# A change to a kernel

A Trainium2 kernel in raw Bass. Each change is traced through the code before it is run; then its result is given, and at the end why.

## The inputs

From the reference program:

~~~python
kernel_name = 'mk_early_fusion_embed_d2_tok_img768_r4_f64e65'
~~~

The reference program's inputs, by name, type and shape:

~~~text
x: float32 [8, 2, 128, 128]
x_txt: int32 [8, 128]
mask_BS_i2_0: int32 [8, 128]
L0_tok_proj_w: float32 [192, 512]
L0_tok_proj_b: float32 [192]
L0_tok_pos_emb: float32 [1, 64, 192]
L0_txt_token_table: float32 [8000, 192]
L0_txt_segm_table: float32 [3, 192]
L0_attn_W_biv: float32 [192, 192]
L0_attn_b_biv: float32 [192]
L0_attn_W_decay: float32 [1, 192]
L0_attn_b_decay: float32 [1]
L0_attn_W_in: float32 [192, 192]
L0_attn_b_in: float32 [192]
L0_ffn_router_w: float32 [192, 8]
L0_ffn_router_b: float32 [8]
L0_ffn_w1: float32 [8, 192, 288]
L0_ffn_b1: float32 [8, 288]
L0_ffn_w2: float32 [8, 288, 192]
L0_ffn_b2: float32 [8, 192]
L1_attn_qkv_w: float32 [576, 192]
L1_attn_proj_w: float32 [192, 192]
L1_attn_proj_b: float32 [192]
L1_ffn_ln_gamma: float32 [192]
L1_ffn_ln_beta: float32 [192]
L1_ffn_router_w: float32 [192, 8]
L1_ffn_w1: float32 [8, 192, 768]
L1_ffn_w2: float32 [8, 768, 192]
~~~

## The kernel

This version passes the check below. Parts that the changes do not touch are left out, as marked.

~~~python
from contextlib import ExitStack
import numpy as np
import concourse.bass as bass
from concourse import mybir
F32 = mybir.dt.float32
BF16 = mybir.dt.bfloat16
I32 = mybir.dt.int32
U32 = mybir.dt.uint32
ALU = mybir.AluOpType
ACT = mybir.ActivationFunctionType
AX = mybir.AxisListType.X
P = 128
B, NPATCH, NTXT, D = 8, 64, 128, 192
T = NPATCH + NTXT
NTOK = B * T
NJ = NTOK // P
NPJ = B * NPATCH // P
KC = 96
NK = D // KC
PD = 512
VOCAB, NSEG = 8000, 3
NB = D // 3
NCH = 4
NE = 8
TOPK = 2
NA = TOPK * NJ
NT = NTOK * TOPK // P + NE - 1
HID0, HID1 = 288, 768
HC0, HC1 = 96, 128
NK3 = D // 64
HALF1 = HID1 // 2
W1R = NK3 * HALF1
NH, HD = 12, 16
ROWS = NTOK + P
NPAD = 8
OROWS = NTOK + NPAD * P
EPS = 1e-5
TCH = 64
NCHUNK = T // TCH
PBLK = (8,) * 7
PAIRS = sum(PBLK)
PAIR0 = T - 2 * PAIRS
# ... lines 43 to 48 stand in the diff
MAGIC = 1.5 * 2.0 ** 23
C_ID, C_IOTA, C_MASK = 0, P, 2 * P
KV = KC + KC // HD
C_THR = C_MASK + KV
C_RST = C_THR + NJ
C_TOK = C_RST + NE * NJ
C_PAD = C_TOK + NA
C_PADQ = C_PAD + 1
C_EPS, C_HPI, C_PART, C_MAGIC = C_PADQ + 32, C_PADQ + 33, C_PADQ + 34, C_PADQ + 35
C_EPS2 = C_MAGIC + 2
C_TOK1 = C_EPS2 + 1
C_LAND = C_TOK1 + NA
C_PAD1 = C_LAND + 32
# ... lines 62 to 68 stand in the diff
DL = D + NE
WKV = D + DL
def build(nc, x, out):
    ctx = ExitStack()
    with ctx:
        def sb(name, shape, dt=F32):
            return ctx.enter_context(nc.sbuf_tensor(name, shape, dt))
        def sem(name):
            return ctx.enter_context(nc.semaphore(name))
        class Chain:
            def __init__(self, eng, s):
                self.eng, self.sem, self.n = eng, s, 0
            def __call__(self, ins):
                self.n += 1
                ins.then_inc(self.sem, 1)
                self.eng.wait_ge(self.sem, self.n)
        DX = D + 64
        D2 = DX + TOPK
        xd = [nc.dram_tensor(f"xn_rows{l}", [ROWS, w], F32, kind="Internal").ap() for l, w in enumerate((D, D2))]
        ybuf = nc.dram_tensor("expert_rows", [NT * P, D], F32, kind="Internal").ap()
        con = sb("con", [P, NCONST])
        ident = con[:, C_ID:C_ID + P]
        iota = con[:, C_IOTA:C_IOTA + P]
        sinpos = sb("sinpos", [P, D])
        segid = sb("segid", [NSEG, 2])
        bp = sb("bp", [P, 2, D])
        h = sb("h", [P, NJ, D])
        xn = sb("xn", [P, NJ, D])
        a1 = sb("a1", [P, NJ, D])
        xT = sb("xT", [P, NK, NTOK])
        st = sb("st", [P, NJ, 6])
        mv = sb("mv", [P, NJ, 2])
        std = sb("std", [P, NJ])
        rstd = sb("rstd", [P, NJ])
        nmr = sb("nmr", [P, NJ])
        ids = sb("ids", [P, B], I32)
        ids2 = sb("ids2", [P, B], I32)
        segt = sb("segt", [NSEG, D])
        wst = sb("wst", [KC + 1, NK, 4, P])
        rw0 = sb("rw0", [KC + 1, NK, NE])
# ... lines 109 to 135 left out
        slf = sb("slf", [P, 4, NA])
        sli = sb("sli", [P, 3, NA], I32)
        iotab = sb("iotab", [P, P], BF16)
        colb = sb("colb", [P, NA], BF16)
        tileb = sb("tileb", [P, NA], BF16)
# ... lines 141 to 194 left out
        comp = [of_pairs(a1f, sum(PBLK[:b]), n) for b, n in enumerate(PBLK[:6])]
# ... lines 196 to 229 left out
        oneA = reg3[:, 0:NA * P // 2].bitcast(BF16).rearrange("p (a r) -> p a r", a=NA)
# ... lines 231 to 235 left out
        oneT = reg3[:, NA * P // 2:NA * (P + 32) // 2].bitcast(BF16).rearrange("p (a q) -> p a q", a=NA)
        oneB = a1[:, :, :].rearrange("p j n -> p (j n)")[:, 0:NA * NV * 16].bitcast(BF16).rearrange(
            "p (a v q) -> p a v q", a=NA, v=NV)
# ... lines 239 to 245 left out
        ys = a1[:, 0:YRING, :]
        NPAIR = NJ // 2
        NBP = B // 2
        psum = ctx.enter_context(nc.psum_tensor("bank", [P, 8 * 512], F32))
        bank = [psum[:, 512 * i:512 * (i + 1)] for i in range(8)]
        two_banks = [psum[:, 1024 * i:1024 * (i + 1)].rearrange("p (s c) -> p s c", s=2) for i in range(4)]
        ld_con = sem("ld_con"); ld_con1 = sem("ld_con1"); ld_segid = sem("ld_segid"); warm_ready = sem("warm_ready"); ld_lab = sem("ld_lab"); ld_ids = sem("ld_ids"); ld_seg = sem("ld_seg")
        ld_patch = sem("ld_patch"); ld_half = [sem(f"ld_half{q}") for q in range(2)]
        ld_pos = sem("ld_pos"); ld_sin = sem("ld_sin"); ld_wst = sem("ld_wst")
        ld_ffn0 = sem("ld_ffn0"); ld_attn = sem("ld_attn"); ld_ffn1 = sem("ld_ffn1"); ld_rt = sem("ld_rt")
        zero_ready = sem("zero_ready"); zero_done = sem("zero_done");
        ids_ready = sem("ids_ready"); ohl_ready = sem("ohl_ready")
        gath = [sem(f"gath{q}") for q in range(4)]
        patch_mm = sem("patch_mm"); seg_mm = sem("seg_mm"); tok_mm = sem("tok_mm")
        ones_ready = sem("ones_ready")
        dve_self = sem("dve_self"); act_self = sem("act_self"); pool_self = sem("pool_self")
        scan_self = [sem("scan_self_a"), sem("scan_self_b")]
        ring_ready = sem("ring_ready"); hist_copied = sem("hist_copied")
        term_ready = sem("term_ready"); pair_mm = sem("pair_mm"); pair_ready = sem("pair_ready")
        odd_ready = sem("odd_ready"); odd_mult = sem("odd_mult")
        var_ready = sem("var_ready"); std_ready = sem("std_ready"); rstd_ready = sem("rstd_ready")
        xn_ready = sem("xn_ready"); xn5_ready = sem("xn5_ready")
        xt_psum = sem("xt_psum"); xT_ready = sem("xT_ready")
        h_ready = sem("h_ready")
        proj_mm = sem("proj_mm"); ev_act = sem("ev_act"); ev_dve = sem("ev_dve")
        sq_ready = sem("sq_ready"); th2_ready = sem("th2_ready"); th_ready = sem("th_ready")
        rk_ready = sem("rk_ready"); turns_ready = sem("turns_ready"); y_ready = sem("y_ready")
        trig_ready = sem("trig_ready"); seg_ev = sem("seg_ev")
        m_ready = sem("m_ready"); cs_ready = sem("cs_ready"); w2_ready = sem("w2_ready"); rd_ready = sem("rd_ready"); neg_ready = sem("neg_ready"); twice_ready = sem("twice_ready")
        q0_ready = sem("q0_ready"); v_ready = sem("v_ready"); vv_ready = sem("vv_ready"); qk_ready = sem("qk_ready")
        sqv_ready = sem("sqv_ready"); asm_mm = sem("asm_mm"); sin_ready = sem("sin_ready"); ld_idw = sem("ld_idw"); base_ready = sem("base_ready"); off_ev = sem("off_ev"); diag_ev = sem("diag_ev"); ev_biv = sem("ev_biv")
        back_mm = sem("back_mm")
        xd_written = sem("xd_written")
        sums_mm = sem("sums_mm"); rsum_ready = sem("rsum_ready"); h_added = sem("h_added"); lg_mm = sem("lg_mm"); ex_in = sem("ex_in"); ex_out = sem("ex_out"); msk_ready = sem("msk_ready")
        rank_mm = sem("rank_mm"); oneB_ready = sem("oneB_ready"); one_ready = sem("one_ready")
        gate_ready = sem("gate_ready")
        slot_ready = sem("slot_ready"); oneP_ready = sem("oneP_ready"); oneS_ready = sem("oneS_ready")
        inv_mm = sem("inv_mm")
        route_done = sem("route_done"); land_ready = sem("land_ready"); turn_come = sem("turn_come")
        xs_ready = [sem(f"xs_ready{s}") for s in range(RING)]
        scat = [sem(f"scat{s}") for s in range(YRING)]
        tx_mm = sem("tx_mm"); tx_ev = sem("tx_ev"); g1_mm = sem("g1_mm"); act_done = sem("act_done")
# ... lines 288 to 294 stand in the diff
        st_mm = sem("st_mm"); st_ev = sem("st_ev"); nd_mm = sem("nd_mm"); att_ready = sem("att_ready")
        at_mm = sem("at_mm"); at_ev = sem("at_ev")
        res_done = sem("res_done"); l3_ev = sem("l3_ev")
        pr_mm = sem("pr_mm"); stored = sem("stored")
        block = ctx.enter_context(nc.Block())
        SLOTS = 32
        NGRP = T // SLOTS
        ring = [bank[2 + b][:, :].rearrange("p (t a c) -> p t a c", a=NCH, c=4) for b in range(2)]
        def slot(i):
            g, s = divmod((i - 1) % (2 * SLOTS), SLOTS)
            return ring[g][:, s]
        LG_BANK = 6
        X_BANKS = (0, 2)
        Y_BANKS = ((6, 7), (0, 1))
        TB = (0, 1, 4, 5)
        ND_BANK = [(6, 7), (6, 7), (6, 7), (2, 3)]
        PR_BANK = [(6, 7), (6, 7), (6, 7), (4, 5)]
        Q_PAIRS = ((0, 2), (2, 2), (4, 1), (5, 1))
        NAACT, NAP = 10, (13, 12)
        biv0 = psum[:, 2 * 512:2 * 512 + 3 * U].rearrange("p (c a t) -> p c a t", c=3, a=NCH)
        dec0 = psum[:, 4 * 512 + 3 * U:6 * 512].rearrange("p (a t) -> p a t", a=NCH)
        inj0 = psum[:, 4 * 512:4 * 512 + 3 * U].rearrange("p (c a t) -> p c a t", c=3, a=NCH)
        BIV_BANK, DEC_BANK, INJ_BANK = (6, 7, 0), 1, (4, 5, 6)
        RECIP_AT = 18
        XT_BASE = {1: 0, 2: NPAIR, 3: NPAIR + 2}
        def trio(i):
            return [i, NPJ + 2 * i, NPJ + 2 * i + 1]
        GROUPS = {1: [list(range(4 * g, 4 * g + 4)) for g in range(3)],
                  2: [list(range(NPJ)), list(range(NPJ, NJ))]}
        ORDER = [j for i in range(NBP) for j in trio(i)]
        GROUPS[3] = [ORDER[2 * n:2 * n + 2] for n in range(NPAIR)]
        LN_BASE = {1: 0, 2: 3, 3: 5, 4: 5 + NPAIR}
        GROUPS[4] = [trio(i) for i in range(NBP)]
        def ln_sem(n, g):
            return LN_BASE[n] + g + 1
        def ln_cols(n, g):
            if n == 2:
                return slice(GROUPS[2][g][0], GROUPS[2][g][-1] + 1)
            m = len(GROUPS[n][0])
            return slice(m * g, m * g + m)
# ... lines 335 to 343 left out
        def theta2(ns, eng, link, c):
            S = sets[c]
            eng.wait_ge(sq_ready, c + 1)
            link(ns.tensor_tensor(S.th[:, 0], S.sq[:, 0], S.sq[:, 1], ALU.add))
            ns.tensor_tensor(S.th[:, 0], S.th[:, 0], S.sq[:, 2], ALU.add).then_inc(th2_ready, 1)
        def squares_of(act, c):
            nc.scalar.activation(sets[c].sq, chunk(biv, c) if c else biv0, ACT.Square).then_inc(sq_ready, 1)
        def theta_of(act, c):
            S = sets[c]
            act.wait_ge(th2_ready, c + 1)
            nc.scalar.activation(S.th[:, 1], S.th[:, 0], ACT.Sqrt, scale=0.25).then_inc(th_ready, 1)
        def root_of(act, c):
            act.wait_ge(twice_ready, 1)
            nc.scalar.activation(sets[c].rd[:, 0], chunk(dec, c), ACT.Sqrt).then_inc(rd_ready, 1)
        def turns_of(act, link, c):
            S = sets[c]
            act.wait_ge(th_ready, c + 1)
            link(nc.scalar.activation(S.yy[:, 0], S.th[:, 1], ACT.Identity, bias=con[:, C_MAGIC:C_MAGIC + 1],
                                      scale=float(1.0 / np.pi)))
            link(nc.scalar.activation(S.yy[:, 0], S.yy[:, 0], ACT.Identity, bias=con[:, C_MAGIC + 1:C_MAGIC + 2]))
            nc.scalar.activation(S.nn[:, 0], S.yy[:, 0], ACT.Copy, scale=-C1)
            nc.scalar.activation(S.nn[:, 1], S.yy[:, 0], ACT.Copy, scale=-C2).then_inc(turns_ready, 1)
        def trig_of(act, link, c):
            sine_of(act, c)
            cosine_of(act, link, c)
        def sine_of(act, c):
            S = sets[c]
            act.wait_ge(y_ready, c + 1)
            nc.scalar.activation(S.trig[:, 0], S.yy[:, 0], ACT.Sin).then_inc(sin_ready, 1)
        def cosine_of(act, link, c):
            S = sets[c]
            link(nc.scalar.activation(S.trig[:, 1], S.yy[:, 0], ACT.Abs))
            nc.scalar.activation(S.trig[:, 2], S.trig[:, 1], ACT.Sin, bias=con[:, C_HPI:C_HPI + 1],
                                 scale=-1.0).then_inc(trig_ready, 1)
        def recip_of(dve, V, link, c):
            S = sets[c]
            dve.wait_ge(th_ready, c + 1)
            link(V.tensor_scalar(S.rk[:, 0], S.th[:, 1], 2.0, 1e-8, ALU.mult, ALU.max))
            V.reciprocal(S.rk[:, 0], S.rk[:, 0]).then_inc(rk_ready, 1)
        def turns(l, i, ring):
# ... lines 384 to 390 stand in the diff
            for q in range(2):
                ts = slice(q * PD // 2, (q + 1) * PD // 2)
                sp.dma_start(patchT[:, :, ts], x["patchT"].rearrange("(k p) t -> p k t", p=P)[:, :, ts]
                             ).then_inc(ld_half[q], 16)
            sp.dma_start(bp[0:NPATCH, 0, :], x["pos"]).then_inc(ld_pos, 16)
            sp.dma_start(bp[NPATCH:P, 0, :], x["pos"]).then_inc(ld_pos, 16)
            sp.dma_start(bp[:, 1, :], x["projb"].partition_broadcast(P)).then_inc(ld_pos, 16)
            sp.dma_start(con[:, 0:NCON0], x["consts"][:, 0:NCON0]).then_inc(ld_con, 16)
            for k in range(NK):
                sp.dma_start(wst[0:KC, k, :, :], x["wst"][k * KC:(k + 1) * KC, :, :]).then_inc(ld_wst, 16)
            sp.dma_start(wst[KC:KC + 1, 1, :, :], x["wst_b"]).then_inc(ld_wst, 16)
            sp.wait_ge(gath[1], 32)
            sp.dma_start(con[:, NCON0:NCONST], x["consts"][:, NCON0:NCONST]).then_inc(ld_con1, 16)
            for k in range(NK):
                rows = slice(k * KC, (k + 1) * KC)
                sp.dma_start(rw0[0:KC, k, :], x["rw0"][rows, :]).then_inc(ld_rt, 16)
                sp.dma_start(rw1[0:KC, k, :], x["rw1"][rows, :]).then_inc(ld_rt, 16)
                sp.dma_start(prw[0:KC, k, 0:D], x["prT"][rows, :]).then_inc(ld_attn, 16)
            sp.dma_start(rw0[KC:KC + 1, 1, :], x["rb0"]).then_inc(ld_rt, 16)
            sp.dma_start(idw, x["idw"].rearrange("p (c w) -> p c w", c=3)).then_inc(ld_idw, 16)
            sp.dma_start(gb[:, :, :], x["gb"]).then_inc(ld_rt, 16)
            sp.dma_start(gb2[:, :, :], x["gb2"]).then_inc(ld_rt, 16)
            sp.dma_start(prw[KC:KC + 1, 1, 0:D], x["prb"]).then_inc(ld_attn, 16)
            sp.wait_ge(xn_ready, NJ)
            sp.wait_ge(zero_ready, 1)
            sp.dma_start(xd[0][NTOK:ROWS, :], zero).then_inc(zero_done, 16)
            sp.dma_start(xd[1][NTOK:ROWS, 0:D], zero).then_inc(zero_done, 16)
            sp.dma_start(xd[1][NTOK:ROWS, D:D2], zero[:, 0:D2 - D]).then_inc(zero_done, 16)
            sp.dma_start(out[NTOK:NTOK + P, :], zero).then_inc(zero_done, 16)
            for e in range(NE):
                sp.dma_start(w1a[0:KC, e, :, :], x["w1a"][e].rearrange("(k p) f -> p k f", p=KC)).then_inc(ld_ffn0, 16)
                sp.dma_start(w2a[0:KC, e, :, :], x["w2a"][e].rearrange("(c p) n -> p c n", p=KC)).then_inc(ld_ffn0, 16)
            sp.dma_start(w1a[KC:KC + 1, :, 1, :], x["b1a"].rearrange("(a e) f -> a e f", a=1)).then_inc(ld_ffn0, 16)
            sp.dma_start(w2a[KC:KC + 1, :, 2, :], x["b2a"].rearrange("(a e) n -> a e n", a=1)).then_inc(ld_ffn0, 16)
            for g in range(3):
                js = slice(4 * g, 4 * g + 4)
                sp.wait_ge(xn_ready, NJ + 4 * g + 4)
                sp.dma_start(tok_rows(xd[0])[:, js, :], xn[:, js, :]).then_inc(xd_written, 16)
            sp.dma_start(qkvw[:, 0, :], x["qkvT"][0:P, :]).then_inc(ld_attn, 16)
            sp.dma_start(qkvw[:, 1, :], x["qkvT"][D - P:D, :]).then_inc(ld_attn, 16)
# ... lines 431 to 433 left out
            for i in range(NT):
                sp.wait_ge(y_ev, i + 1)
                sp.dma_start(ybuf[i * P:(i + 1) * P, :], ys[:, i % YRING, :]).then_inc(y_st[i % YRING], 16)
# ... lines 437 to 460 left out
            wait_results(sp, scat)
        @block.gpsimd
        def _(pool):
# ... lines 464 to 512 left out
            for b, n in enumerate(PBLK):
                i0 = PAIR0 + 2 * sum(PBLK[:b])
                first, second = Mt[:, i0:i0 + 2 * n:2], Mt[:, i0 + 1:i0 + 2 * n:2]
                pool.wait_ge(m_ready, (i0 + 2 * n - 1) // TCH + 1)
                if b == 0:
                    pool.wait_ge(ev_act, 8)
                if b >= 2:
                    pool.wait_ge(pair_mm, b - 1)
                for k in range(3):
                    for r in range(3):
                        ins = nc.gpsimd.tensor_tensor(term[b % 2][k][:, 0:n, :, r, :],
                                                      second[:, :, :, r, k:k + 1].to_broadcast([P, n, NCH, 4]),
                                                      first[:, :, :, k, :], ALU.mult)
                    ins.then_inc(term_ready, 1)
            for first, end in zip(ODD, ODD[1:]):
                n, i0, i1 = end - first, PAIR0 + 2 * first, PAIR0 + 2 * end
                pool.wait_ge(hist_copied, (i1 - 2 - 1) // SLOTS + 1)
                for r in range(3):
                    ins = G.tensor_tensor(podd[:, 0:n, :, r, :], Mt[:, i0:i1:2, :, r, :], hist[:, i0:i1:2], ALU.mult)
                link(ins)
                link(G.tensor_tensor(podd[:, 0:n, :, :, 0:2], podd[:, 0:n, :, :, 0:2], podd[:, 0:n, :, :, 2:4], ALU.add))
                link(G.tensor_tensor(hist[:, i0 + 1:i1:2, :, 0:3], podd[:, 0:n, :, :, 0], podd[:, 0:n, :, :, 1], ALU.add))
            pool.sem_inc(odd_ready, 1)
            def route_share(l):
                G = nc.gpsimd
                pool.wait_ge(slot_ready, l + 1)
                for a in range(NAACT, NAP[l]):
                    G.tensor_scalar(oneA[:, a, :], iotab[:, :], slf[:, 2, a:a + 1], None,
                                    ALU.is_equal).then_inc(oneP_ready, 1)
            def gather(l, i):
                if i >= RING:
                    pool.wait_ge(tx_ev if l else tx_mm, l * NT + i - RING + 1)
                pool.indirect_dma_start(xs[:, i % RING, 0:(D, D2)[l]], None, xd[l],
                                        bass.IndirectOffsetOnAxis(ap=idxs[:, i:i + 1], axis=0)
                                        ).then_inc(xs_ready[i % RING], 16)
            def rows_written(l):
                pool.wait_ge(xd_written, 16 * (3, 16)[l])
                pool.wait_ge(zero_done, 16 * 4)
                pool.wait_ge(route_done, l + 1)
            def first_dma():
                rows_written(0)
                for i in range(NT):
                    gather(0, i)
# ... lines 556 to 575 stand in the diff
                ahead = RING + 2
                for i in range(ahead):
                    gather(1, i)
                pool.wait_ge(stored, 32)
                pool.wait_ge(land_ready, 1)
                for i in range(NT):
                    if i + ahead < NT:
                        gather(1, i + ahead)
                    write(i)
            route_share(0)
            first_dma()
            wait_results(pool, y_st)
            results_back(0)
            link(nc.gpsimd.memset(vb[:, :, KC:KV], 1.0))
            results_back(1)
            nc.gpsimd.memset(attT[KC:KC + 1, 1, :], 1.0).then_inc(att_ones, 1)
            for n in range(2, NPAIR):
                results_back(n)
            for i in range(NBP):
                c = slice(3 * i, 3 * i + 3)
                pool.wait_ge(rstd_ready, ln_sem(4, i))
                link(nc.gpsimd.tensor_scalar(onep[:, c], rs2[:, 0, c], 1.0, None, ALU.add))
                pool.wait_ge(xn5_ready, 3 * i + 3)
                for n, j in enumerate(trio(i)):
                    q = 3 * i + n
                    ins = nc.gpsimd.tensor_scalar(h[:, j, :], h[:, j, :], onep[:, q:q + 1], nm2[:, 0, q:q + 1],
                                                  ALU.mult, ALU.add)
                ins.then_inc(res_done, 1)
            route_share(1)
            second_dma()
        @block.scalar
        def _(act):
            link = Chain(act, act_self)
            act.dma_start(ids[:, :], x["ids"]).then_inc(ld_ids, 16)
            act.dma_start(lab, x["labels"].partition_broadcast(NSEG)).then_inc(ld_lab, 16)
            act.dma_start(segid[:, :], x["consts"][0:NSEG, C_PART:C_PART + 2]).then_inc(ld_segid, 16)
            act.dma_start(segt[:, :], x["segm"]).then_inc(ld_seg, 16)
            act.dma_start(sinpos[:, :], x["sinpos"]).then_inc(ld_sin, 16)
            act.wait_ge(ld_con, 16)
            link(nc.scalar.activation(std[:, 0:1], con[:, C_EPS:C_EPS + 1], ACT.Sqrt))
            def ln_std(n, g):
                m = ln_sem(n, g)
                js = ln_cols(n, g)
                act.wait_ge(var_ready, m)
                if n == 4:
                    nc.scalar.activation(sd2[:, 1, js], mv[:, js, 1], ACT.Sqrt, bias=con[:, C_EPS2:C_EPS2 + 1],
                                         scale=1.0 + EPS)
                nc.scalar.activation(sd2[:, 0, js] if n == 4 else std[:, js], mv[:, js, 1], ACT.Sqrt,
                                     bias=con[:, C_EPS:C_EPS + 1]).then_inc(std_ready, 1)
            def ln_norm(n, g, src):
                act.wait_ge(rstd_ready, ln_sem(n, g))
                if n == 2 and g == 0:
                    for i in range(4):
                        last = nc.scalar.activation(nmr[:, i:i + 1], mv[:, i, 0:1], ACT.Identity, scale=rstd[:, i:i + 1])
                    link(last)
                    link(nc.scalar.activation(nmr[:, 0:4], nmr[:, 0:4], ACT.Copy, scale=-1.0))
                for j, i in zip(GROUPS[n][g], range(NJ)[ln_cols(n, g)]):
                    nc.scalar.activation(xn[:, i, :], src[:, j, :], ACT.Identity,
                                         bias=nmr[:, i:i + 1], scale=rstd[:, i:i + 1]).then_inc(xn_ready, 1)
            ln_std(1, 0)
# ... lines 636 to 649 left out
            def xt_evac(q):
                act.wait_ge(xt_psum, q + 1)
                col = 256 * (q % NPAIR)
                nc.scalar.activation(xT[0:KC, :, col:col + 256],
                                     bank[q % 2][0:KC, :].rearrange("p (k t) -> p k t", k=NK),
                                     ACT.Copy).then_inc(xT_ready, 1)
# ... lines 656 to 761 left out
            xt_evac(NPAIR)
            xt_evac(NPAIR + 1)
# ... lines 764 to 784 left out
            def experts(l, func, hid):
                def nonlin(i, p):
                    act.wait_ge(g1_mm, l * NT + i + 1)
# ... lines 788 to 800 left out
                def copy_w2(i, p, e):
                    if i >= 2:
                        act.wait_ge(g2_mm, l * NT + i - 1)
# ... lines 804 to 816 left out
                for i in range(NT):
                    if l and i + 2 < NT:
                        e = copy_w1(i + 2, i % 2)
                    if i + 1 < NT:
                        nonlin(i + 1, (i + 1) % 2)
                    if l and i + 2 < NT:
# ... lines 823 to 834 left out
            def xt3_evac(q):
                act.wait_ge(xt_psum, XT_BASE[3] + q + 1)
                nc.scalar.activation(xT3[:, q, :], bank[q % 2][:, 0:3 * P], ACT.Copy).then_inc(xT_ready, 1)
# ... lines 838 to 895 left out
        def _(dve):
# ... lines 897 to 935 left out
            def xt_evac_pair(n, q):
                dve.wait_ge(xt_psum, XT_BASE[n] + q + 1)
                V.tensor_copy(xT[0:KC, :, 256 * q:256 * q + 256],
                              bank[q % 2][0:KC, :].rearrange("p (k t) -> p k t", k=NK)).then_inc(xT_ready, 1)
# ... lines 940 to 971 left out
            V.tensor_copy(colb[:, :], con[:, C_TOK:C_TOK + NA])
# ... lines 973 to 1028 left out
            def pair_steps(b):
                dve.wait_ge(pair_ready, b + 1)
                for i in range(PBLK[b]):
                    p = sum(PBLK[:b]) + i
# ... lines 1033 to 1085 left out
            def route(l):
# ... lines 1087 to 1167 left out
                bq = [P, NA, 32]
# ... lines 1169 to 1173 left out
                for a in range(NAP[l], NA):
# ... lines 1175 to 1194 left out
                    dve.sem_inc(route_done, 1)
                    V.tensor_scalar(sel[:, 1, :], slot_v, float(NTOK + 1), None, ALU.is_ge)
                    link(V.tensor_scalar(sel[:, 0, :], slot_v, float(NTOK + 1), None, ALU.is_lt))
                    link(V.scalar_tensor_tensor(out=pad, in0=slot_v, scalar=0.0, in1=con[:, C_PAD1:C_PAD1 + 32],
                                                op0=ALU.is_equal, op1=ALU.mult))
                    link(V.tensor_tensor(idx2[:, :], idxs[:, :], pad, ALU.add))
                    same = etf[:, 1, 1:32]
                    link(V.tensor_tensor(same, etf[:, 0, 1:32], etf[:, 0, 0:31], ALU.is_equal))
                    link(V.scalar_tensor_tensor(out=same, in0=etf[:, 0, 1:32], scalar=float(NE), in1=same,
                                                op0=ALU.is_ge, op1=ALU.max))
                    V.scalar_tensor_tensor(out=land[:, 1:32], in0=same, scalar=-16.0, in1=con[0:1, C_LAND + 1:C_LAND + 32],
                                           op0=ALU.mult, op1=ALU.add).then_inc(land_ready, 1)
            def experts(l, hid, hc):
                nhc = hid // hc
                def evac_x(i, p):
                    dve.wait_ge(tx_mm, l * NT + i + 1)
                    if l == 0:
                        src = bank[p][:, 0:2 * P].rearrange("p (k t) -> p k t", k=NK)
                        V.tensor_copy(xTs[0:KC, p, :, :], src[0:KC]).then_inc(tx_ev, 1)
                    else:
                        dst = xT64[:, p, :, :].rearrange("p k (s t) -> p k s t", s=2)
                        src = two_banks[X_BANKS[i == 1]]
                        row = xs[:, i % RING, DX:D2]
                        link(V.tensor_tensor(gs[:, i:i + 1], row[:, 0:1], sel[:, 0, i:i + 1], ALU.mult))
                        V.scalar_tensor_tensor(out=gs[:, i:i + 1], in0=row[:, 1:2], scalar=sel[:, 1, i:i + 1],
                                               in1=gs[:, i:i + 1], op0=ALU.mult, op1=ALU.add)
                        for k in range(NK3):
                            ins = V.tensor_scalar(dst[:, k], src[:, :, 64 * k:64 * k + 64], gb2[:, 0, k:k + 1],
                                                  gb2[:, 1, k:k + 1], ALU.mult, ALU.add)
                        ins.then_inc(tx_ev, 1)
                def copy_w(i, p):
                    e = dve.value_load(et[0:1, i:i + 1], min_val=0, max_val=NE - 1)
                    V.tensor_copy(w1r[:, p, 0:W1R // 2],
                                  w1b.rearrange("p e f -> p (e f)")[:, bass.ds(e * W1R, W1R // 2)]
                                  ).then_inc(w1r_dve, 1)
                def evac_h(i, p):
                    dve.wait_ge(th_mm, l * NT + i + 1)
                    V.tensor_copy(hTs[0:hc, p, 0:nhc * P], bank[4 + p][0:hc, 0:nhc * P]).then_inc(th_ev, 1)
                def evac_y(i):
# ... lines 1234 to 1240 stand in the diff
                        y0, y1 = (bank[b][:, 0:D] for b in Y_BANKS[i == NT - 1])
                        link(V.tensor_scalar(ys[:, s, :], y0, gs[:, i:i + 1], None, ALU.mult))
                        V.scalar_tensor_tensor(out=ys[:, s, :], in0=y1, scalar=gs[:, i:i + 1],
                                               in1=ys[:, s, :], op0=ALU.mult, op1=ALU.add).then_inc(y_ev, 1)
                if l:
                    dve.wait_ge(ld_ffn1, 16 * 4 * NE)
                for p in range(2):
                    if l:
                        copy_w(p, p)
                    evac_x(p, p)
                if l == 0:
                    evac_x(2, 0)
                    for i in range(NT):
                        if i + 3 < NT:
                            evac_x(i + 3, (i + 1) % 2)
                        evac_h(i, i % 2)
                        if i >= 1:
                            evac_y(i - 1)
                    evac_y(NT - 1)
                    return
                for i in range(NT):
                    if i + 2 < NT:
                        evac_x(i + 2, i % 2)
                        copy_w(i + 2, i % 2)
                    evac_y(i)
            route(0)
            V.memset(hTs[KC:KC + 1, :, 0:3 * P], 1.0)
            experts(0, HID0, HC0)
            V.tensor_scalar(xTs[0:KC, 0, 0, :], con[0:KC, C_ONE:C_ONE + P], gb[:, 1, 0:1], None, ALU.mult)
            V.tensor_scalar(xTs[0:KC, 0, 1, :], con[0:KC, C_ONE:C_ONE + P], gb[:, 1, 1:2], None, ALU.mult)
            for k in range(NK):
                V.tensor_scalar(xTs[0:KC, 1, k, :], con[0:KC, C_ONE:C_ONE + P], gb[:, 2, k:k + 1], None, ALU.mult)
                V.tensor_scalar(rwg[:, k, :], rw1[0:KC, k, :], gb[:, 0, k:k + 1], None, ALU.mult)
            dve.wait_ge(ld_attn, 16 * 8)
            for v in range(3):
                ins = V.tensor_scalar(qkvw[:, v, 3 * D:3 * D + NE], qkvw[:, v, 3 * D:3 * D + NE],
                                      qkvw[:, v, WQ - 1:WQ], None, ALU.mult)
            ins.then_inc(bb_ready, 1)
            V.tensor_copy(colb[:, :], con[:, C_TOK1:C_TOK1 + NA])
            dve.wait_ge(bias_mm, 1)
            V.tensor_copy(rsum[:, :, :], bank[7][:, 0:2 * NE].rearrange("p (v e) -> p v e", v=2))
# ... lines 1282 to 1288 stand in the diff
                        ins = V.scalar_tensor_tensor(out=h[:, j, :], in0=y[:, q, :], scalar=gate[:, k, j:j + 1],
                                                     in1=h[:, j, :], op0=ALU.mult, op1=ALU.add)
                    link(ins)
                ln_start(3, n, h)
            def k_evac(n):
                dve.wait_ge(kv_mm, n + 1)
                V.tensor_scalar(kb[:, 2 * n:2 * n + 2, :], two_banks[1][:, :, 0:D],
                                0.0, float(HD) ** -0.5, ALU.max, ALU.add).then_inc(k_ev, 1)
            def q_evac(c):
                first, r = Q_PAIRS[c]
                dve.wait_ge(q_mm, c + 1)
                qv = qT[:, :, 256 * first:256 * (first + r)].rearrange("p m (r a t) -> p m r a t", r=r, a=2)
                for a in range(2):
                    V.tensor_scalar(qv[:, :, :, a],
                                    bank[4 + a][0:KC, 0:2 * r * P].rearrange("p (m r t) -> p m r t", m=2, r=r),
                                    0.0, float(HD) ** -0.5, ALU.max, ALU.add).then_inc(q_ev, 1)
            def state(i):
                dve.wait_ge(st_mm, i + 1)
                if i >= 2:
                    dve.wait_ge(nd_mm, i - 1)
                for a in range(2):
                    ins = V.tensor_tensor(kvm[:, i % 2, 2 * a:2 * a + 2],
                                          bank[4 + a][0:KC, 0:2 * KV].rearrange("p (g n) -> p g n", g=NK),
                                          con[0:KC, C_MASK:C_MASK + KV].unsqueeze(1).to_broadcast([KC, NK, KV]),
                                          ALU.mult)
                ins.then_inc(st_ev, 1)
            def ratio(i):
                dve.wait_ge(nd_mm, i + 1)
                b0, b1 = (bank[n] for n in ND_BANK[i])
                txt = b0[:, 0:4 * KV].rearrange("p (a n) -> p a n", a=4)
                pat = b1[:, 0:2 * KV].rearrange("p (a n) -> p a n", a=2)
                hg = KC // HD
                zz = z[:, :, :].rearrange("p j (a n) -> p (j a) n", n=hg)
                V.tensor_scalar(zz[:, 2:6], txt[:, :, KC:KV], 1e-6, None, ALU.add)
                link(V.tensor_scalar(zz[:, 0:2], pat[:, :, KC:KV], 1e-6, None, ALU.add))
                link(V.reciprocal(z[:, :, :], z[:, :, :]))
                t = 3 * i
                for lo, n, ps, dst in ((0, 2, pat, att[:, t:t + 1, :]), (2, 4, txt, att[:, t + 1:t + 3, :])):
                    V.tensor_tensor(dst.rearrange("p j (a n e) -> p (j a) n e", n=hg, e=HD),
                                    ps[:, :, 0:KC].rearrange("p a (n e) -> p a n e", e=HD),
# ... lines 1329 to 1432 left out
        def _(pe):
# ... lines 1434 to 1466 left out
            def t_pair(n, q):
                m = XT_BASE[n]
# ... lines 1469 to 1474 left out
                if m + q >= 2:
                    pe.wait_ge(xT_ready, m + q - 1)
# ... lines 1477 to 1481 left out
            def logits():
                pe.wait_ge(pair_ready, len(PBLK))
                pe.wait_ge(xT_ready, XT_BASE[2] + 2)
# ... lines 1485 to 1489 left out
            def ranks(l):
# ... lines 1491 to 1498 left out
                order = [*range(NAACT, NAP[l]), *range(half), *range(NAP[l], NA), *range(half, NAACT)]
                keep_busy((16, 14)[l], 2)
                pe.wait_ge(oneB_ready, l + 1)
                for n, a in enumerate(order):
# ... lines 1503 to 1506 left out
                    else:
                        pe.wait_ge(one_ready, l * (NA - NAP[0]) + a - NAP[l] + 1)
                    ins = MM(bank[6][:, 0:NV * 32], oneA[:, a, :],
                             oneB[:, a, 0:NV, :].rearrange("p v q -> p (v q)"),
                             start=(n == 0), stop=(n == NA - 1))
                ins.then_inc(inv_mm, 1)
                keep_busy((24, 16)[l], 7)
            def experts(l, hid, hc, w1, w2, biased):
# ... lines 1515 to 1520 left out
                def t_x(i):
                    s = i % RING
                    pe.wait_ge(xs_ready[s], 16 * (turns(l, i, RING) + 1))
# ... lines 1524 to 1527 left out
                    else:
                        if i >= 2:
                            pe.wait_ge(tx_ev, NT + (i if i > 2 else 1))
# ... lines 1531 to 1539 left out
                def g1(i, p, e):
                    pe.wait_ge(tx_ev, l * NT + i + 1)
# ... lines 1542 to 1560 left out
                def t_h(i, p):
                    pe.wait_ge(act_done, l * NT + i + 1)
# ... lines 1563 to 1565 left out
                def g2(i, p, e):
                    if l == 0:
                        pe.wait_ge(th_ev, i + 1)
                    else:
                        pe.wait_ge(act_done, NT + i + 1)
                        pe.wait_ge(w2r_act, i + 1)
                    if l:
                        if i < NT - 1:
                            pe.wait_ge(y_ev, NT + i)
                    elif i >= 2:
                        pe.wait_ge(y_ev, i - 1)
                    for c in range(nhc):
# ... lines 1578 to 1583 left out
                        for a in range(2):
                            rs = slice(64 * a, 64 * a + 64)
                            ins = MM(bank[Y_BANKS[i == NT - 1][a]][:, 0:D], hT2[rs, p, c * P:(c + 1) * P],
# ... lines 1587 to 1592 left out
                if l == 0:
# ... lines 1594 to 1599 left out
                    for i in range(NT):
                        if i + 2 < NT:
                            e.append(expert_of(i + 2))
                        if i + 3 < NT:
                            t_x(i + 3)
                        t_h(i, i % 2)
                        if i + 2 < NT:
# ... lines 1607 to 1609 left out
                    g2(NT - 1, (NT - 1) % 2, e[NT - 1])
# ... lines 1611 to 1614 left out
                for i in range(NT):
                    if i + 2 < NT:
                        t_x(i + 2)
                    if i + 1 < NT:
# ... lines 1619 to 1635 left out
            pe.wait_ge(xT_ready, 2)
# ... lines 1637 to 1651 left out
            pe.wait_ge(xT_ready, NPAIR)
# ... lines 1653 to 1676 left out
            def pair_sums(b):
                n, i0 = PBLK[b], PAIR0 + 2 * sum(PBLK[:b])
# ... lines 1679 to 1728 left out
            pair_sums(1)
            t_pair(2, 0)
            t_pair(2, 1)
            for b in range(2, len(PBLK)):
                pair_sums(b)
            pe.wait_ge(xT_ready, XT_BASE[2] + 2)
            pe.wait_ge(pair_ready, 5)
            pe.wait_ge(base_ready, 1)
            def by_component(ch):
                return bank[TB[ch]][:, 0:3 * LW].rearrange("p (c w) -> p c w", c=3)
            for ch in range(NCH):
                for f in range(2):
                    MM(by_component(ch)[:, :, 64 * f:64 * f + 64], ident,
                       h[:, NPJ + ch + 4 * f, :].rearrange("p (n c) -> p c n", c=3), start=(f == 0), stop=False)
                MM(by_component(ch)[:, :, P:LW], ident, basew[:, ch], start=False, stop=False)
            pe.wait_ge(pair_ready, 7)
            keep_busy(5, 7)
            logits()
            keep_busy(5, 7)
            pe.wait_ge(ld_idw, 16)
            pe.wait_ge(odd_ready, 2)
            pe.wait_ge(hist_copied, NGRP)
            for ch in range(NCH):
                for c in range(3):
                    ins = MM(by_component(ch)[:, c, :], hist[:, NPATCH + 1:T + 1, ch, c], idw[:, c, :],
                             start=False, stop=(c == 2))
                ins.then_inc(back_mm, 1)
            ranks(0)
            experts(0, HID0, HC0, w1a, w2a, True)
            pe.wait_ge(bb_ready, 1)
            pe.wait_ge(ld_attn, 16 * 8)
            for v in range(3):
                for k in range(NK):
                    lhs = (con[0:KC, C_ONE:C_ONE + P], xTs[0:KC, 0, k, :], xTs[0:KC, 1, k, :])[v]
                    MM(bank[7][:, v * NE:(v + 1) * NE], lhs, (rw1 if v == 1 else rwg)[0:KC, k, :],
                       start=(k == 0), stop=(k == NK - 1))
            for m in range(NK):
                for k in range(NK):
                    ins = MM(bank[7][0:KC, (3 + m) * NE:(4 + m) * NE], prn[:, k, m * KC:(m + 1) * KC], rwg[:, k, :],
# ... lines 1768 to 1774 stand in the diff
                pe.wait_ge(xT_ready, XT_BASE[3] + n - 1)
                if attended:
                    pe.wait_ge(at_ev, 2 * attended)
                two = xn[:, 2 * n:2 * n + 2, :].rearrange("p j n -> p (j n)")
                for v in range(3):
                    ins = nc.tensor.transpose(bank[n % 2][:, v * P:(v + 1) * P], two[:, v * P:(v + 1) * P], ident)
                ins.then_inc(xt_psum, 1)
            def kv_mms(n):
                pe.wait_ge(xT_ready, XT_BASE[3] + n + 1)
                if n:
                    pe.wait_ge(k_ev, n)
                    pe.wait_ge(v_ev, n)
                for a in range(2):
                    MM(bank[2 + a][:, 0:WKV], xT3[:, n, 2 * a * P:(2 * a + 1) * P], qkvw[:, a, D:D + WKV],
                       start=True, stop=False)
                for a in range(2):
                    rs = slice(64 * a, 64 * a + 64)
                    ins = MM(bank[2 + a][:, 0:WKV], xT3[rs, n, P:2 * P], qkvw[rs, 2, D:D + WKV],
                             start=False, stop=True)
                ins.then_inc(kv_mm, 1)
            def q_mms(c):
                first, r = Q_PAIRS[c]
                pairs = slice(first, first + r)
                if c:
                    pe.wait_ge(st_ev, c)
                def half(m):
                    return slice(m * r * P, (m + 1) * r * P)
                for m in range(2):
                    for a in range(2):
                        MM(bank[4 + a][0:KC, half(m)], qkvw[:, a, m * KC:(m + 1) * KC],
                           xT3[:, pairs, 2 * a * P:(2 * a + 1) * P], start=(m == 0), stop=False)
                for m in range(2):
                    for a in range(2):
                        rs = slice(64 * a, 64 * a + 64)
                        ins = MM(bank[4 + a][0:KC, half(m)], qkvw[rs, 2, m * KC:(m + 1) * KC],
                                 xT3[rs, pairs, P:2 * P], start=False, stop=(m == 1))
                ins.then_inc(q_mm, 1)
            def sums(i):
                pe.wait_ge(att_ones, 1)
# ... lines 1814 to 1828 left out
            def numden(i):
# ... lines 1830 to 1834 left out
                else:
                    pe.wait_ge(k_ev, NPAIR)
                    pe.wait_ge(v_ev, NPAIR)
# ... lines 1838 to 1856 left out
            def t_att(i):
                pe.wait_ge(att_ready, 2 * i + 2)
                pe.wait_ge(xT_ready, XT_BASE[3] + min(NPAIR, 4 + 2 * i))
# ... lines 1860 to 1917 left out
def constants():
# ... lines 1919 to 1929 left out
    c[:, C_TOK:C_TOK + NA] = P * np.arange(NA)[None, :]
    c[:, C_PAD] = NTOK + 1 + p
    c[:, C_PADQ:C_PADQ + 32] = TOPK * NTOK + 1 + P * np.arange(32)[None, :] + p[:, None]
    c[:, C_LAND:C_LAND + 32] = np.array(LANDED)[None, :]
# ... lines 1934 to 1941 left out
    c[:, C_TOK1:C_TOK1 + NA] = P * np.concatenate([order, NJ + order])[None, :]
# ... lines 1943 to 1984 left out
    be = a["L1_ffn_ln_beta"].reshape(NK, KC).T
# ... lines 1986 to 2002 left out
~~~

## The check

Each version is built for the chip and then run in the instruction-level simulator with its race detector on. The run must end, and the outputs must be finite and agree with the reference within bounds. A version can fail by a data race, a semaphore race, a deadlock, NaN or inf, wrong values, a read of memory that it has not written, or a refusal by the build. The simulator fills memory that was never written with NaN and refuses most reads of bytes that still belong to an earlier tile. The race detector takes semaphore waits and drains, with what follows from them, as order. Queue order serves between TensorE's matmuls and transposes, except in the row-tile case below; on another engine it does not order a compute instruction's write after an earlier compute instruction's read, whatever the distance. It also counts as data races, when nothing orders them, two engines on one PSUM bank and 32-partition quadrant, reads included; two matmuls from different row tiles of one tiling mode into one bank and quadrant; and two Pool instructions in which different Q7 cores both read or both write the same 16 partitions, the cores being counted from each operand's start partition. A wait on an engine's compute instruction covers its earlier compute instructions. Most reads of SBUF or PSUM bytes last written under another tensor's name are refused, padding included.

## Change 1, to the kernel above

~~~diff
--- before.py
+++ after.py
@@ -43,6 +43,7 @@
 RING = 4
 NWARM = 12
 YRING = 8
+SCAT0 = 2 * NA // (2 * YRING)
 NV = 2
 C1 = 3.140625
 C2 = np.pi - C1
@@ -62,7 +63,7 @@
 NCON0 = C_PAD1 + 32
 C_TRI, C_ONE = NCON0, NCON0 + P
 NCONST = NCON0 + 2 * P
-LANDED = [16 * ((i - 1) // YRING + 1) if i else 16
+LANDED = [16 * (SCAT0 + (i - 1) // YRING + 1) if i else 16
           for i in range(32)]
 LAND = (min(LANDED[1:]) - 16, max(LANDED))
 WQ = 3 * D + NE + 1
@@ -288,7 +289,6 @@
         w1r_act = sem("w1r_act"); w2r_act = sem("w2r_act"); w1r_dve = sem("w1r_dve")
         th_mm = sem("th_mm"); th_ev = sem("th_ev"); g2_mm = sem("g2_mm"); y_ev = sem("y_ev")
         y_st = [sem(f"y_st{s}") for s in range(YRING)]
-        acc_ld = [sem(f"acc_ld{g}") for g in range(NPAIR)]
         att_ones = sem("att_ones"); base1_ready = sem("base1_ready"); pr_read = sem("pr_read")
         kv_mm = sem("kv_mm"); k_ev = sem("k_ev"); v_ev = sem("v_ev"); q_mm = sem("q_mm"); q_ev = sem("q_ev")
         bb_ready = sem("bb_ready"); bias_mm = sem("bias_mm"); rwg_ready = sem("rwg_ready")
@@ -384,7 +384,7 @@
             return l * sum(1 for n in range(NT) if n % ring == i % ring) + i // ring
         def wait_results(eng, done):
             for s in range(YRING):
-                eng.wait_ge(done[s], 16 * sum(1 for i in range(NT) if i % YRING == s))
+                eng.wait_ge(done[s], 16 * (sum(1 for i in range(NT) if i % YRING == s) + (0 if done is y_st else SCAT0)))
         @block.sync
         def _(sp):
             sp.dma_start(projT, x["projT"].rearrange("(k p) n -> p k n", p=P)).then_inc(ld_patch, 16)
@@ -556,20 +556,20 @@
             def results_back(n):
                 for q in (2 * n, 2 * n + 1):
                     for k, buf in enumerate((xn, a1)):
-                        a = k * NJ + ORDER[q]
+                        a, g = k * NJ + ORDER[q], 2 * q + k
                         pool.indirect_dma_start(buf[:, q, :], None, ybuf,
                                                 bass.IndirectOffsetOnAxis(ap=sli[:, 0, a:a + 1], axis=0)
-                                                ).then_inc(acc_ld[n], 16)
+                                                ).then_inc(scat[g % YRING], 16)
             def second_dma():
                 def write(i):
                     pool.wait_ge(y_ev, NT + i + 1)
                     if i == 1:
-                        pool.wait_ge(scat[0], 16 * (turns(0, 0, YRING) + 1))
+                        pool.wait_ge(scat[0], 16 * (SCAT0 + 1))
                     if i >= 2:
                         landed = pool.value_load(land[0:1, i:i + 1], min_val=LAND[0], max_val=LAND[1])
                         pool.wait_ge(scat[(i - 1) % YRING], landed)
                         pool.sem_inc(turn_come, 1)
-                        pool.wait_ge(scat[(i - 2) % YRING], 16 * (turns(0, i - 2, YRING) + 1))
+                        pool.wait_ge(scat[(i - 2) % YRING], 16 * (SCAT0 + turns(0, i - 2, YRING) + 1))
                     pool.indirect_dma_start(out, bass.IndirectOffsetOnAxis(ap=idx2[:, i:i + 1], axis=0),
                                             ys[:, i % YRING, :], None, compute_op=ALU.add).then_inc(scat[i % YRING], 16)
                 rows_written(1)
@@ -1234,7 +1234,7 @@
                     s = i % YRING
                     dve.wait_ge(g2_mm, l * NT + i + 1)
                     if i >= YRING:
-                        dve.wait_ge((y_st, scat)[l][s], 16 * turns(0, i, YRING))
+                        dve.wait_ge((y_st, scat)[l][s], 16 * (turns(0, i, YRING) + l * SCAT0))
                     if l == 0:
                         V.tensor_copy(ys[:, s, :], bank[6 + i % 2][:, 0:D]).then_inc(y_ev, 1)
                     else:
@@ -1282,7 +1282,8 @@
             V.tensor_copy(prw[0:KC, :, D:DL], bank[7][0:KC, 3 * NE:5 * NE].rearrange("p (m e) -> p m e", m=NK))
             V.tensor_copy(prw[KC:KC + 1, 1, D:DL], bank[7][KC:KC + 1, 2 * NE:3 * NE]).then_inc(rwg_ready, 1)
             def rows_back(n):
-                dve.wait_ge(acc_ld[n], 16 * 4)
+                for g in range(4 * n, 4 * n + 4):
+                    dve.wait_ge(scat[g % YRING], 16 * (g // YRING + 1))
                 for k, y in ((0, xn), (1, a1)):
                     for q in (2 * n, 2 * n + 1):
                         j = ORDER[q]
@@ -1768,7 +1769,7 @@
                              start=(k == 0), stop=(k == NK - 1))
             ins.then_inc(bias_mm, 1)
             keep_busy(18, 6)
-            pe.wait_ge(acc_ld[0], 16 * 4)
+            pe.wait_ge(scat[3], 16)
             keep_busy(12, 6)
             def rows_t(n, attended):
                 pe.wait_ge(xn_ready, 2 * NJ + 2 * n + 2)
~~~

### Trace

1. The hunks, in order.
- Constants: `SCAT0 = 2 * NA // (2 * YRING)` is added.
- `LANDED` is shifted by SCAT0. It feeds the `C_LAND` columns of con and the bounds `LAND`.
- Semaphores: the six `acc_ld` are removed.
- `wait_results`: SCAT0 is added for every list except `y_st`.
- `results_back`: each indirect DMA ybuf -> xn or a1 now increments `scat[g % YRING]`, with `g = 2 * q + k`.
- `write(i)`: the waits on scat are shifted by SCAT0.
- `evac_y`: the reuse wait on ys is shifted by `l * SCAT0`.
- `rows_back(n)`: one wait on `acc_ld[n]` becomes four waits on scat.
- PE: `acc_ld[0]` at 64 becomes `scat[3]` at 16.

2. Sizes. T = 192, NTOK = 1536, NJ = 12, NA = 24, NPAIR = 6. NT = 3072/128 + 7 = 31. SCAT0 = 48 // 16 = 3. `results_back` runs for n = 0..5 with q = 0..11 and k = 0..1, so g = 0..23. Each of the 8 scat semaphores receives 24/8 = 3 DMAs, or 48 counts. SCAT0 matches that.

3. Do the later totals agree? In `wait_results(sp, scat)`, s = 0..6 have four writes each (i = s, s+8, s+16, s+24), giving 16 * 7 = 112. s = 7 has three, giving 96. In `evac_y` with l = 1, i = 8 waits scat[0] >= 16 * (1 + 3) = 64, which is 48 plus write 0. i = 30 waits scat[6] >= 16 * 6 = 96, which is 48 plus writes 6, 14 and 22. With l = 0 the term is zero and y_st is used. These counts agree.

4. `write(i)`. At i = 1, scat[0] >= 64 means write 0 has landed. At i = 2, `landed` is LANDED[2] = 16 * (3 + 0 + 1) = 64 on scat[1], or 48 when the `same` term subtracts 16, and 48 is already reached. scat[0] >= 16 * (3 + 0 + 1) = 64. At i = 16, LANDED[16] = 16 * (3 + 1 + 1) = 80 on scat[7], which is 48 plus writes 7 and 15; scat[6] is waited at 16 * (3 + 1 + 1) = 80. At i = 30, LANDED = 16 * (3 + 3 + 1) = 112 on scat[5], which is 48 plus writes 5, 13, 21 and 29. LAND = (48, 112) holds every value. The table in con is built from the same `LANDED`. No count here is off.

5. Can a write in `second_dma` meet a `results_back` DMA still in flight on its semaphore? `write(0)` waits `y_ev` at NT + 1. That DVE instruction is in experts(1). The row additions of `rows_back` feed the third norm and all that follows, so all pairs' DMAs are consumed before it. The calls of `rows_back` are in lines left out, but `ln_start(3, n, h)` is needed for each n. This boundary is not the weak place.

6. Inside `results_back`, which DMAs share one semaphore? scat[0] gets g = 0 (n = 0, q = 0, k = 0), g = 8 (n = 2, q = 4) and g = 16 (n = 4, q = 8). scat[3] gets g = 3, 11 and 19. Formerly `acc_ld[n]` had exactly four DMAs and its wait asked for all 64 counts, so no subset could satisfy it.

7. Does anything on Pool hold g = 8 until g = 0 has landed? The Pool text is `results_back(0)`, `link(nc.gpsimd.memset(vb[:, :, KC:KV], 1.0))`, `results_back(1)`, a memset of attT with `att_ones`, then `for n in range(2, NPAIR): results_back(n)`. The link waits `pool_self`, which only the memset's completion raises. There is no wait on scat, on DVE or on any other consumer in that stretch. The function body of `results_back` holds no wait either. All 24 DMAs can therefore be outstanding together.

8. Does issue order on the Pool queue help? The Trainium skill, in its DMA page, says two DMAs through the same engine or queue are not ordered. It also says that with two DMAs in flight on one semaphore, the early engine completions of the later one can fill the count for the earlier one. It calls for one semaphore per in-flight slot.

9. The consumer: `rows_back(0)` runs g = 0..3 with `dve.wait_ge(scat[g % YRING], 16 * (g // YRING + 1))`, so scat[0] >= 16. The three DMAs can bring 48 counts. Sixteen of them may be a mixture of g = 0 and g = 8, or all from g = 8. `rows_back(2)` waits scat[0] >= 32 with g = 16 possibly in flight, giving the same ambiguity. Only `rows_back(4)` and `rows_back(5)` ask for the full 48, and so are exact. DVE then reads `y[:, q, :]` of xn for q = 0, which g = 0 writes, so data would be stale on a bad schedule. The suspicion stands: different increments can meet the wait.

10. Is g = 8 ordered behind DVE's wait by a longer path? For that, Pool would need a wait on something after `rows_back(0)`. Its first such wait is `rstd_ready` of `ln_sem(4, i)`, after all 24 DMAs. No path exists.

11. PE: `pe.wait_ge(scat[3], 16)` can likewise be met by g = 11 or g = 19. It replaces a wait between two `keep_busy` calls, and its own data effect is small, but the ambiguity is the same.

12. The other uses of rings in the kernel do not share this pattern. `gather` waits on tx_mm or tx_ev before refilling slot i % RING, so one DMA is in flight per xs_ready. Writes i and i + 8 are separated by the wait on scat[(i - 2) % YRING].

13. Deadlock is excluded, since all thresholds are reachable. Space is unchanged apart from fewer semaphores. Values on an ordinary simulated schedule would likely be right, because g = 0 usually lands first. The certain fault is that waits at 16 and 32 on a scat semaphore can be met by increments of up to three unordered DMAs. The unordered read of xn or a1 is its consequence. The forecast is a semaphore race on the scat waits, met first at PE's scat[3] or in `rows_back(0)`.

Verdict before the run: it fails with a semaphore race (chance of passing: 7 in 100).

### Result

The version failed with a semaphore race.

~~~text
SemaphoreRace: Pool (I-585) increments semaphore 202:scat0 from 16 to 32 and is not ordered after DVE (I-4231)'s wait for it >= 16, which can be met by Pool (I-558) (incremented it to 16) and also by this update: on hardware the wait may pass after either.
~~~

## Trying a fix

Steps 7 and 9 found it: I-558 is g = 0, I-585 is g = 8, and I-4231 is the wait of `rows_back(0)` for scat0 >= 16. Pool must see the previous count land before it reuses a semaphore, which also protects PE's `scat[3]` wait.

~~~diff
--- before.py
+++ after.py
@@ -558,4 +558,6 @@
                     for k, buf in enumerate((xn, a1)):
                         a, g = k * NJ + ORDER[q], 2 * q + k
+                        if g >= YRING:
+                            pool.wait_ge(scat[g % YRING], 16 * (g // YRING))
                         pool.indirect_dma_start(buf[:, q, :], None, ybuf,
                                                 bass.IndirectOffsetOnAxis(ap=sli[:, 0, a:a + 1], axis=0)
~~~

For g = 8..15 Pool waits for 16, for g = 16..23 for 32, so every increment follows those counted by the waits of DVE and PE. Totals stay 48 per semaphore. The new waits need only DMAs already issued, so they add no deadlock. Write 0 and its successors follow DVE through `y_ev`, likely after all six `rows_back` calls. The remaining risk is a fault in left-out lines or in the run-time `landed` wait, hidden by the first. Chance of passing: 87 in 100.

The patched version passed the check.

The run confirms that the patched version passes; it was not run on a chip. The patch cures the fault: counts 16 and 32 are now exact. It gives up having all 24 DMAs outstanding, with at most eight left in flight. "Pool must see the previous count land" is too strong: a Pool wait ordered after DVE's and PE's waits would serve too. That write 0 follows all six `rows_back` calls was a guess at left-out lines.

## Why change 1 failed

The rule comes from the message and from how a wait for at least a count works: an increment that the wait did not count, and that could meet it in place of one that it counted, has to be ordered after the wait, or after the increments that the wait counted. Before the change, `acc_ld[n]` belonged to one group, and its wait asked for all 64 counts of its four DMAs, so no other increment could meet it.

A chip could be harmed too. The Trainium skill's page on DMA says that two DMAs in flight on one semaphore can fill each other's count, and that a shared queue does not order their landing. DVE could read rows of `xn` or `a1` that have not landed (not run).

The trace in hindsight. The forecast of the trace was right, and by the reported cause. Steps 6, 7 and 9 decided it. Step 5 leaned on left-out calls of `rows_back`. Step 13 left open whether PE's scat[3] or `rows_back(0)` comes first; the message names a DVE wait. The recounts hold: 24 DMAs over 8 semaphores give 48 each, and the later thresholds 64, 80, 96 and 112 match. The patched version keeps those shifted counts, and its new wait also puts g = 11 after the landing of g = 3, which makes PE's `pe.wait_ge(scat[3], 16)` from step 11 exact.

To carry over. When DMAs that had one semaphore per group are moved onto a shared ring of semaphores, check for each wait on a part of a slot's total that the next DMA there is ordered, directly or through other waits, after that wait or after the landing of the DMAs it counts, because a matching total does not protect the partial waits.
